# A change to a kernel

A Trainium2 kernel in raw Bass. Each change is traced through the code before it is run; then its result is given, and at the end why.

## The inputs

From the reference program:

~~~python
kernel_name = 'mk_decoder_postln_d2_seqx_r8_4d0361'
~~~

The reference program's inputs, by name, type and shape:

~~~text
x: float32 [4, 256, 128]
ctx_1024: float32 [4, 256, 128]
L0_attn_Wq: float32 [128, 1024]
L0_attn_bq: float32 [1024]
L0_attn_Wk: float32 [128, 1024]
L0_attn_bk: float32 [1024]
L0_attn_Wv: float32 [128, 1024]
L0_attn_bv: float32 [1024]
L0_attn_Wo: float32 [1024, 128]
L0_attn_bo: float32 [128]
L0_xattn_Wq: float32 [128, 1024]
L0_xattn_Wkv: float32 [128, 2048]
L0_xattn_Wo: float32 [1024, 128]
L0_xattn_null_kv: float32 [2, 64]
L0_xattn_q_scale: float32 [64]
L0_xattn_k_scale: float32 [64]
L0_xattn_ln_in_g: float32 [128]
L0_xattn_ln_in_b: float32 [128]
L0_xattn_ln_ctx_g: float32 [128]
L0_xattn_ln_ctx_b: float32 [128]
L0_xattn_ln_out_g: float32 [128]
L0_xattn_ln_out_b: float32 [128]
L0_ffn_ln1_g: float32 [128]
L0_ffn_ln1_b: float32 [128]
L0_ffn_ln2_g: float32 [128]
L0_ffn_ln2_b: float32 [128]
L0_ffn_Wq: float32 [128, 128]
L0_ffn_bq: float32 [128]
L0_ffn_Wk: float32 [128, 128]
L0_ffn_bk: float32 [128]
L0_ffn_Wv: float32 [128, 128]
L0_ffn_bv: float32 [128]
L0_ffn_Wp: float32 [128, 128]
L0_ffn_bp: float32 [128]
L0_ffn_gate_W: float32 [128, 8]
L0_ffn_gate_b: float32 [8]
L0_ffn_exp_W1: float32 [8, 128, 512]
L0_ffn_exp_b1: float32 [8, 512]
L0_ffn_exp_W2: float32 [8, 512, 128]
L0_ffn_exp_b2: float32 [8, 128]
L1_attn_Wq: float32 [128, 128]
L1_attn_bq: float32 [128]
L1_attn_Wk: float32 [128, 128]
L1_attn_bk: float32 [128]
L1_attn_Wv: float32 [128, 128]
L1_attn_bv: float32 [128]
L1_ffn_w1_w: float32 [512, 128]
L1_ffn_w1_s: float32 [512]
L1_ffn_w2_w: float32 [512, 128]
L1_ffn_w2_s: float32 [512]
L1_ffn_h1_w: float32 [512, 512]
L1_ffn_h1_s: float32 [512]
L1_ffn_h2_w: float32 [512, 512]
L1_ffn_h2_s: float32 [512]
L1_ffn_w3_w: float32 [128, 512]
L1_ffn_w3_s: float32 [128]
~~~

## The kernel

This version passes the check below. Parts that the changes do not touch are left out, as marked.

~~~python
from contextlib import ExitStack
import concourse.bass as bass
from concourse import mybir
F32 = mybir.dt.float32
BF16 = mybir.dt.bfloat16
I32 = mybir.dt.int32
U32 = mybir.dt.uint32
ALU = mybir.AluOpType
ACT = mybir.ActivationFunctionType
AX = mybir.AxisListType
B, S, D = 4, 256, 128
P = 128
NC = B * S // P
CB = S // P
H, A = 16, 64
PAIRS = H // 2
HD = D // H
E, FF = 8, 4 * D
FILL = [(16, 1), (17, 5), (18, 3), (19, 7), (20, 8), (21, 8), (22, 4)]
MORE, TILES, REGION, PACKED = 7, 15, 512, 8192
PACK = 2 * FF + FF // 128 + D
ND = 7
YS = 15
ROW = D + 4
ROWS_T = E * REGION + (MORE + 1) * P
ARENA = 40000
FC = FF // P
LN_EPS = 1e-5
NORM_EPS = 1e-12
MASKED = 1e30
COLS = {}
# ... lines 32 to 36 left out
NCOLS = sum(w for _, w in COLS.values())
ROWS = {}
# ... lines 39 to 41 left out
NROWS = sum(w for _, w in ROWS.values())
class Chain:
    def __init__(self, eng, sem):
        self.eng, self.sem, self.n = eng, sem, 0
    def done(self, ins):
        self.n += 1
        ins.then_inc(self.sem, 1)
    def mark(self, ins):
        self.done(ins)
        return self.n
    def after(self, mark):
        self.eng.wait_ge(self.sem, mark)
    def step(self, ins):
        self.done(ins)
        self.eng.wait_ge(self.sem, self.n)
def decoder(nc, t):
    ctx = ExitStack()
    with ctx:
        def sb(name, shape, dt=F32):
            return ctx.enter_context(nc.sbuf_tensor(name, shape, dt))
        def sem(name):
            return ctx.enter_context(nc.semaphore(name))
        RING = 4
        ring = ctx.enter_context(nc.psum_tensor("ring", [P, RING, 512], F32))
        ptb = ctx.enter_context(nc.psum_tensor("ptb", [P, CB, 512], F32))
        obank = ctx.enter_context(nc.psum_tensor("obank", [P, 512], F32))
        misc = ctx.enter_context(nc.psum_tensor("misc", [P, 512], F32))
# ... lines 69 to 72 left out
        ident = sb("ident", [P, P])
        CONSTS = [-0.5, LN_EPS, float(A) ** 0.5, -float(A) ** 0.5]
# ... lines 75 to 82 left out
        def col(name, i=0, lo=0, hi=P):
            o = COLS[name][0] + i
            return cols[lo:hi, o:o + 1]
        def row(name):
            o, w = ROWS[name]
            return rows[:, o:o + w]
        def rowb(name, n):
            return row(name).unsqueeze(1).broadcast_to([P, n, ROWS[name][1]])
# ... lines 91 to 94 left out
        xs_dram = [nc.dram_tensor("xs%d" % i, (ROWS_T, ROW), F32, kind="Internal").ap() for i in range(2)]
        yt_dram = [nc.dram_tensor("yt%d" % i, (1 + 2 * S * CB + ROWS_T, D), F32, kind="Internal").ap() for i in range(2)]
# ... lines 97 to 107 left out
        def take(shape):
            lo, n = taken[0], 1
            for d in shape[1:]:
                n *= d
            taken[0] += n
            assert taken[0] <= ARENA
            names = "abcd"[:len(shape) - 1]
            return arena[0:shape[0], lo:lo + n].rearrange(f"p ({' '.join(names)}) -> p {' '.join(names)}",
                                                          **dict(zip(names, shape[1:])))
# ... lines 117 to 146 left out
        def ln_stats(ch, src, n):
            for i in range(n):
                ins = nc.vector.bn_stats(st[:, i, :], src(i))
            ch.step(ins)
            for i in range(n):
                ins = nc.vector.bn_aggr(mv[:, i, :], st[:, i, :])
            return ins
        def ln_power(ch, n):
            ch.step(nc.gpsimd.tensor_tensor(veps[:, 0:n], mv[:, 0:n, 1], const[:, 1, 0:n], ALU.add))
            return nc.gpsimd.tensor_tensor(rstd[:, 0:n], veps[:, 0:n], half[:, 0:n], ALU.pow)
        TL = 3
        NP = 2 * B * PAIRS
        STEPS = NP + 2 * TL + 8
# ... lines 160 to 198 left out
        def nulls(b, q):
            o = 4 * q
            return ssn[:, b % 2, o:o + 4].rearrange("p (c h) -> p c h", c=CB)
        cst, ring_done, ring_free = sem("cst"), sem("ring_done"), sem("ring_free")
# ... lines 203 to 217 left out
        def pool_ln(pool, ch, n, dst, src):
            i = n % 2
            pool.wait_ge(var_ready, n + 1)
            ch.step(nc.gpsimd.tensor_tensor(lve[:, :], lmv[:, i, :, 1], const[:, 1, 0:CB], ALU.add))
            ch.step(nc.gpsimd.tensor_tensor(lrs[:, i, :], lve[:, :], half[:, 0:CB], ALU.pow))
            for c in range(CB):
                ins = nc.gpsimd.tensor_scalar(dst[:, c, :], src[:, c, :], lmv[:, i, c, 0:1], lrs[:, i, c:c + 1], ALU.subtract, ALU.mult)
            return ins
        G = 4
        NG = H // G
        NGR = B * NG
        CT = 1
        PR = 3
        VW = 32
        RG = P // G
        SW = P + S
        TU = 3
# ... lines 235 to 241 left out
        DYN = taken[0]
        pr = take([P, PR, G, SW])
        prT = [take([P, G, CB, S]) for i in range(2)]
        oN, oTn = take([P, 2, CB, D]), take([P, 2, S])
        nmax, nrs = take([P, NGR, 8]), take([P, NGR, 8])
        x1 = take([P, 2, CB, D])
        lmv2, lve2, lrs2 = take([P, B, CB, 2]), take([P, B, CB]), take([P, B, CB])
        ARENA_TOP = taken[0]
# ... lines 250 to 264 left out
        FIRST = -3
        C_AT = NP + 1
        OVER = NP - 1
        CSTEPS = NGR + CT + 6
        c_head, c_tail, c_dve = [{s: [] for s in range(FIRST, CSTEPS)} for i in range(3)]
        for b in range(B):
            s0 = NG * b
            end = s0 + NG + CT + 2
            if b >= 2:
                (c_head[5] if b == 2 else c_tail[9]).append(("CX", b))
            c_tail[-1 if b == 1 else s0 - 2].append(("QK", b))
            c_head[s0].append(("V", b))
            c_head[end].append(("OT", b))
            c_tail[end].append(("OUT", b))
            c_dve[end + 1].append(("hat", b))
            c_tail[end + 1].append(("X2", b))
            c_head[end + 2].append(("GATE", b))
            c_head[end + 3].append(("RANK", b))
        (c_ring_done, c_ring_free, c_max, c_pt_done, c_pt_free, c_pt_act, c_o_done, c_o_free, c_ones, kz_pool,
         c_var, c_rstd, c_xhat, c_dve_steps, c_pool_steps) = map(sem, [
             "c_ring_done", "c_ring_free", "c_max", "c_pt_done", "c_pt_free", "c_pt_act", "c_o_done", "c_o_free", "c_ones", "kz_pool",
              "c_var", "c_rstd", "c_xhat", "c_dve_steps", "c_pool_steps"])
        KZ_AT = {-1: 0, 2: 1, 7: 2, 11: 3}
        ring_at, misc_at = {}, {}
        def count_narrow(s):
            for e in c_head[s]:
                misc_at[e] = len(misc_at)
            if 0 <= s - CT - 2 < NGR:
                misc_at["tr", s - CT - 2] = len(misc_at)
            for e in c_tail[s]:
                misc_at[e] = len(misc_at)
        for s in range(STEPS):
            if s < NP:
                misc_at["pair", s] = len(misc_at)
            if 1 <= s <= NP:
                for h in range(2):
                    ring_at["S", s - 1, h] = len(ring_at)
            for e in misc_extras[s]:
                misc_at[e] = len(misc_at)
# ... lines 304 to 309 left out
        U = 2 * TILES
        HT = NC // 2
        HB = B // 2
        def tile_of(u):
            hf, i = u // TILES, u % TILES
            return (hf, i, None) if i < E else (hf, i, MORE * hf + i - E)
        def expert_w(u):
            hf, i, n = tile_of(u)
            w = M_st[:, i, :] if n is None else M_dy[n % ND][:, :]
            return w[:, 0:FF], w[:, FF:2 * FF].rearrange("p (h d) -> p h d", d=D), w[:, 2 * FF:2 * FF + FC], w[:, 2 * FF + FC:PACK]
        def unit(n):
            return TILES * (n // MORE) + E + n % MORE
        PIECES = [
# ... lines 323 to 338 left out
        ORDER = []
# ... lines 340 to 347 left out
        FILLED = n
        def ln_chunks(e):
            kind, n, k = e
            return range(HT * n + k, HT * n + k + 1) if kind == "ln_f" else range(CB * n, CB * n + CB)
        def unit_x(u):
            hf, i, n = tile_of(u)
            return xst[:, hf, i, :] if n is None else xdy[n % ND][:, :]
        def scatters(u):
            return 16 * (u // YS + 1)
# ... lines 357 to 369 left out
        def xbank(e):
            return (obank, misc)[x_at[e] % 2]
        def x_freed(e):
            return x_free[x_at[e] % 2], x_at[e] // 2 + 1
        taken[0] = 0
        NT = B * (B + 1) // 2
# ... lines 376 to 395 left out
        with nc.Block() as block:
            @block.sync
            def _(sp):
# ... lines 399 to 427 left out
                def tokens(hf):
                    sp.wait_ge(scattered[hf], 16 * 2 * HT)
                    sp.dma_start(xst[:, hf, :, :], xs_dram[hf][0:E * REGION, :].rearrange("(e r) d -> r e d", r=REGION)[0:P]).then_inc(xs_in[hf], 16)
                def listed_tile(n):
                    hf, i = n // MORE, n % MORE
                    v = sp.value_load(listed[0:1, hf, i:i + 1], min_val=0, max_val=(E - 1) * PACKED + ROWS_T - P)
                    return (v >> 13).with_bounds(min_val=0, max_val=E - 1), (v & (PACKED - 1)).with_bounds(min_val=0, max_val=ROWS_T - P)
                def expert(n, e, row_):
                    hf, k = n // MORE, n % ND
                    if n >= ND:
                        u = unit(n - ND)
                        sp.wait_ge(y_slot[u % YS], scatters(u))
                    sp.dma_start(xdy[k][:, :], xs_dram[hf][bass.ds(row_, P), :]).then_inc(loadD[k], 16)
                    sp.dma_start(M_dy[k][:, :], t["M_pack"][bass.ds(e, 1)].rearrange("o p f -> (o p) f")).then_inc(loadD[k], 16)
                def results(hf):
                    for u in range(TILES * hf + TILES - YS, TILES * hf + TILES):
                        sp.wait_ge(y_slot[u % YS], scatters(u))
                    if hf:
                        sp.wait_ge(combined, HB)
                    sp.dma_start(gath[:, :, :, :].rearrange("p j k d -> p j (k d)"),
                                 yt_dram[hf][1:1 + 2 * S * CB, :].rearrange("(j p k) d -> p j (k d)", p=P, k=2)).then_inc(gathered, 16)
                tokens(0)
                sp.wait_ge(list_ready, 1)
                where = [listed_tile(n) for n in range(MORE)]
                sp.wait_ge(c_o_done, NGR)
                for n in range(MORE):
                    expert(n, *where[n])
# ... lines 455 to 469 left out
            def _(act):
                act.dma_start(cols[:, :], t["cols"]).then_inc(loadC, 16)
                act.dma_start(A_wk[:, 0:2 * P], t["A_wk"][:, 0:2 * P]).then_inc(load_first, 16)
                act.wait_ge(cst, 3)
                nc.scalar.activation(scrap[:, :], const[:, 0, 0:1], ACT.Exp)
                act.wait_ge(consts_ready, 1)
                def from_narrow(extras):
                    for e in extras:
# ... lines 478 to 481 left out
                        if kind == "QK":
                            if b >= 2:
                                act.wait_ge(kz_pool, 2 * (b - 1))
                            nc.scalar.activation(kTc[:, b % 2, :], misc[:, S:2 * S], ACT.Identity, bias=col("C_bk"))
                            ins = nc.scalar.activation(qTc[:, b % 2, :], misc[:, 0:S], ACT.Identity, bias=col("C_bq"),
                                                       scale=-float(HD) ** -0.5)
                        elif kind == "V":
                            if b >= 2:
                                act.wait_ge(c_o_done, NG * (b - 1))
                            ins = nc.scalar.copy(vtn[:, b % 2, :, :, 0:HD], misc[:, 0:S].rearrange("p (c h d) -> p c h d", c=CB, d=HD))
                        elif kind == "OT":
                            ins = nc.scalar.activation(oTn[:, b % 2, :], misc[:, 0:S], ACT.Identity, bias=col("C_bv"))
                        elif kind == "CX":
                            ins = nc.scalar.activation(xn_all[:, b * S:(b + 1) * S], misc[:, 0:S], ACT.Identity, bias=col("C_ln1_b"),
                                                       scale=col("C_ln1_g"))
                        elif kind == "X2":
                            ins = nc.scalar.activation(xn_all[:, b * S:(b + 1) * S], misc[:, 0:S], ACT.Identity, bias=col("C_ln2_b"),
                                                       scale=col("C_ln2_g"))
                        elif kind == "RANK":
                            n = (CB + b % 2) * E
                            ins = nc.scalar.copy(ranks[:, 0:n], misc[:, 0:n])
                        else:
                            ins = nc.scalar.copy(logits[:, CB * b:CB * b + CB, :], misc[:, 0:CB * E].rearrange("p (c e) -> p c e", c=CB))
                        ins.then_inc(misc_free, 1)
                def narrow_step(s):
                    from_narrow(c_head[s])
                    if 0 <= s < NGR:
                        if s >= PR:
                            act.wait_ge(c_pt_done, TU * (s - PR + 1))
                        for r in range(G):
                            if r % 2 == 0:
                                act.wait_ge(c_max, 2 * s + r // 2 + 1)
                            nc.scalar.activation(pr[:, s % PR, r, 0:P], ring[:, r, 0:P], ACT.Exp, bias=nmax[:, s, r:r + 1], scale=-1.0)
                            nc.scalar.activation(pr[:, s % PR, r, P:SW], ring[:, r, P:SW], ACT.Exp, bias=nmax[:, s, G + r:G + r + 1],
                                                 scale=-1.0).then_inc(c_ring_free, 1)
                    if CT <= s < NGR + CT:
                        g = s - CT
                        n = TU * g + 2
                        act.wait_ge(c_pt_done, n + 1)
                        if g >= 2:
                            act.wait_ge(c_o_done, g - 1)
                        nc.scalar.copy(prT[g % 2][:, 2:4, :, P:S].rearrange("p h k q -> p (h k) q"),
                                       ptb[:, n % 2, :].rearrange("p (h q) -> p h q", q=P)).then_inc(c_pt_act, 1)
                    if CT < s <= NGR + CT:
                        g = s - CT - 1
                        act.wait_ge(c_o_done, g + 1)
                        if g >= 2:
                            act.wait_ge(misc_done, misc_at["tr", g - 2] + 1)
                        nc.scalar.copy(oT4[g % 2][:, :], obank[:, 0:S]).then_inc(c_o_free, 1)
                    from_narrow(c_tail[s])
                def tail_step(e):
                    kind, u, i = e
                    if kind == "gate":
                        act.wait_ge(gap_ready, HB * (u + 1))
                        nc.scalar.activation(e2[:, HT * u:HT * u + HT], gap[:, HT * u:HT * u + HT], ACT.Exp).then_inc(e2_ready, 1)
                    elif kind == "exp":
                        act.wait_ge(d_arg, u + 1)
                        s3 = sc[:, u * (u + 1) // 2:(u + 1) * (u + 2) // 2, :]
                        nc.scalar.activation(s3, s3, ACT.Exp, scale=float(HD) ** -0.5).then_inc(d_exp, 1)
                    elif kind in ("T_c", "T_d", "T_e") and (u >= HB or kind == "T_e"):
                        act.wait_ge(x_done, x_at[e] + 1)
# ... lines 543 to 563 left out
                    elif kind == "gated":
                        n = t_ring_at["gated", u, i, 0]
                        act.wait_ge(t_ring_done, n + 1)
                        nc.scalar.activation(f_a[:, u, i, :], ring[:, n % RING, :], ACT.Silu, scale=col("F_s1", i)).then_inc(silu_ready, 1)
                    elif kind in ("hid1", "hid2"):
                        n = t_ring_at[kind, u, i]
                        dst, s = (f_b, "F_h1") if kind == "hid1" else (f_a, "F_h2")
                        act.wait_ge(t_ring_done, n + 1)
                        nc.scalar.activation(dst[:, u, i, :], ring[:, n % RING, :], ACT.Gelu, scale=col(s, i)).then_inc(t_ring_free, 1)
                def weighted_sums(k):
                    act.wait_ge(o_done, k)
# ... lines 575 to 587 left out
                def null_weights(s):
                    for kind, b, r in misc_extras[s]:
                        if kind == "pnT":
                            act.wait_ge(misc_done, misc_at[kind, b, r] + 1)
                            nc.scalar.copy(pnT[0:H, :], misc[0:H, 0:S]).then_inc(misc_free, 1)
# ... lines 593 to 654 left out
                    if s - C_AT >= FIRST:
                        narrow_step(s - C_AT)
                for s in range(STEPS - C_AT, CSTEPS):
                    narrow_step(s)
                    for e in fill.get(s, []):
                        tail_step(e)
                for e in ORDER[FILLED:]:
                    tail_step(e)
            @block.tensor
            def _(pe):
                def ring_bank(key):
                    n = ring_at[key]
                    if n >= RING:
                        pe.wait_ge(ring_free, n - RING + 1)
                    return ring[:, n % RING, :]
                def misc_bank(key):
                    if misc_at[key]:
                        pe.wait_ge(misc_free, misc_at[key])
                pe.wait_ge(load_first, 48)
                def t_bank(key):
                    n = t_ring_at[key]
                    if n >= RING:
                        pe.wait_ge(t_ring_free, n - RING + 1)
                    else:
                        pe.wait_ge(mid_free, U)
                        pe.wait_ge(tile_free, U)
                    return ring[:, n % RING, :]
                def narrow_tiles(g, u):
                    n = TU * g + u
                    if u == 0:
                        pe.wait_ge(c_ring_free, G * (g + 1))
                    if g == 0 and u < 2:
                        pe.wait_ge(pt_free, CB * NP)
                    elif u == 1:
                        pe.wait_ge(c_pt_act, g)
                    else:
                        pe.wait_ge(c_pt_free, 2 * g + u // 2)
                    for k in range(4):
                        r, lo = (k, 0) if u == 0 else (2 * (u - 1) + k // 2, P + k % 2 * P)
                        ins = nc.tensor.transpose(ptb[:, n % 2, k * P:(k + 1) * P], pr[:, g % PR, r, lo:lo + P], ident[:, :])
                    ins.then_inc(c_pt_done, 1)
                def mask(g, r):
                    if g >= 1:
                        pe.wait_ge(c_ring_free, G * (g - 1) + r + 1)
                    nc.tensor.matmul(ring[:, r, :].rearrange("p (k q) -> p k q", q=S)[:, :, 0:P], identb[:, :], causal[:, :], start=True,
                                     stop=False, skip_group_check=True)
                def narrow_extra(e, s):
# ... lines 702 to 710 left out
                    for c in range(CB):
# ... lines 712 to 735 left out
                        elif kind == "RANK":
                            if c == 0:
                                pe.wait_ge(sel_ready, b + 1)
                                nc.tensor.matmul(misc[:, 0:CB * E], tri[:, :], picked[:, CB * b:CB * b + CB, :], start=True, stop=False,
                                                 skip_group_check=True)
                                ins = nc.tensor.matmul(misc[:, E:2 * E], ones[:, :], picked[:, CB * b, :], start=False, stop=True,
                                                       skip_group_check=True)
                            elif b % 2:
                                for j in (CB * b - 2, CB * b - 1):
                                    nc.tensor.matmul(misc[:, 0:CB * E].rearrange("p (c e) -> p c e", c=CB), ones[:, :],
                                                     picked[:, j, :].unsqueeze(1).broadcast_to([P, CB, E]), start=False, stop=True,
                                                     skip_group_check=True)
                                for j in range(4):
                                    ins = nc.tensor.matmul(misc[:, CB * E:(CB + 1) * E], ones[:, :], picked[:, CB * b - 2 + j, :], start=j == 0,
                                                           stop=j == 3, skip_group_check=True)
                    ins.then_inc(misc_done, 1)
                def narrow_scores(s):
                    if 0 <= s < NGR:
                        b, q = s // NG, s % NG
                        pe.wait_ge(kz_pool, 2 * b + q // 2 + 1)
                        if s == 0:
                            pe.wait_ge(ring_free, len(ring_at))
                        for r in range(0 if s == 0 else 2, G):
                            mask(s, r)
                        for c, cols_c in enumerate((slice(0, P), slice(P, SW))):
                            for r in range(G):
                                lanes = slice(RG * r, RG * (r + 1))
                                ins = nc.tensor.matmul(ring[:, r, cols_c], qTc[lanes, b % 2, c * P:(c + 1) * P], kzn[lanes, b % 2, q, 0:(c + 1) * P],
                                                       start=False, stop=True, skip_group_check=True)
                                if c:
                                    ins.then_inc(c_ring_done, 1)
                def narrow_step(s):
                    if s:
                        narrow_scores(s)
                    for e in c_head[s]:
                        narrow_extra(e, s)
                    if CT < s <= NGR + CT:
                        g = s - CT - 1
                        b, q = g // NG, g % NG
                        pe.wait_ge(c_pt_free, 2 * (g + 1))
                        pe.wait_ge(c_pt_act, g + 1)
                        pe.wait_ge(misc_free, misc_at["V", b] + 1)
                        pe.wait_ge(c_ones, 1)
                        if g >= 1:
                            pe.wait_ge(c_o_free, g)
                        else:
                            pe.wait_ge(o_free, NP + TL)
                        for kc in range(CB):
                            for j in range(G):
                                ins = nc.tensor.matmul(obank[VW * j:VW * j + VW, kc * P:S], vtn[:, b % 2, kc, G * j + q, :],
                                                       prT[g % 2][:, j, kc, kc * P:S], start=kc == 0, stop=True, skip_group_check=True)
                        ins.then_inc(c_o_done, 1)
                    if 0 <= s - CT - 2 < NGR:
                        g = s - CT - 2
                        pe.wait_ge(c_o_free, g + 1)
                        pe.wait_ge(misc_free, misc_at["tr", g])
                        for c in range(CB):
                            ins = nc.tensor.transpose(misc[:, c * P:(c + 1) * P], oT4[g % 2][:, c * P:(c + 1) * P], ident[:, :])
                        ins.then_inc(misc_done, 1)
                    if CT <= s < NGR + CT:
                        narrow_tiles(s - CT, 0)
                        narrow_tiles(s - CT, 1)
                    for e in c_tail[s]:
                        narrow_extra(e, s)
                    if 0 <= s < NGR - 1:
                        mask(s + 1, 0)
                        mask(s + 1, 1)
                    if CT <= s < NGR + CT:
                        narrow_tiles(s - CT, 2)
                def turn(u):
                    hf, i, n = tile_of(u)
                    if u == 0:
                        pe.wait_ge(c_ring_free, G * NGR)
                    else:
                        pe.wait_ge(tile_free, u)
                    if n is None:
                        pe.wait_ge(xs_in[hf], 16)
                    else:
                        pe.wait_ge(loadD[n % ND], 32 * (n // ND + 1))
                    nc.tensor.transpose(ring[:, 3, 0:P], unit_x(u)[:, 0:D], ident[:, :]).then_inc(tile_done, 1)
                def tail_step(e):
                    kind, u, i = e
                    if e in x_at:
                        if x_at[e] >= 2:
                            pe.wait_ge(x_free[x_at[e] % 2], x_at[e] // 2)
                        else:
                            pe.wait_ge(c_o_free, NGR)
                            pe.wait_ge(misc_free, len(misc_at))
                        bank = xbank(e)
# ... lines 825 to 861 left out
                    elif kind == "out":
# ... lines 863 to 866 left out
                        else:
                            pe.wait_ge(c_pt_free, 2 * NGR)
                            pe.wait_ge(c_pt_act, NGR)
                        for hc in range(FC):
                            ins = nc.tensor.matmul(ptb[:, u % 2, 0:D], mid[u % 3][:, hc, :], w2[:, hc, :], start=hc == 0, stop=hc == FC - 1)
                        ins.then_inc(out_done, 1)
                    elif kind == "gated":
# ... lines 874 to 877 left out
                        for w, weights in enumerate((F_w1, F_w2)):
                            nc.tensor.matmul(t_bank(("gated", hf, i, w)), weights[:, i * P:(i + 1) * P], xn_all[:, hf * 512:(hf + 1) * 512],
                                             start=True, stop=True).then_inc(t_ring_done, 1)
                    elif kind in ("hid1", "hid2"):
                        hf = u
# ... lines 883 to 904 left out
                def pair(s):
                    bb, q = s // PAIRS, s % PAIRS
                    misc_bank(("pair", s))
                    if s == 2:
                        pe.wait_ge(loadW["A_wq"], 16)
                        pe.wait_ge(loadW["A_wk"], 16)
                    if s == PAIRS - 4:
                        pe.wait_ge(loadX, 16)
                    if bb < B:
                        xb = xTa[:, bb * S:(bb + 1) * S]
                        nc.tensor.matmul(misc[:, 0:S], A_wq[:, q * P:(q + 1) * P], xb, start=True, stop=True)
                        ins = nc.tensor.matmul(misc[:, S:2 * S], A_wk[:, q * P:(q + 1) * P], xb, start=True, stop=True)
                    else:
                        if q == 0:
                            pe.wait_ge(khat_ready, 4 * (bb - B + 1))
                        for c in range(CB):
                            ins = nc.tensor.transpose(misc[:, c * P:(c + 1) * P], ktok[(bb - B) % 3][:, c, q * P:(q + 1) * P], ident[:, :])
                    ins.then_inc(misc_done, 1)
                for s in range(STEPS):
                    if s == C_AT:
                        narrow_scores(0)
                    if s < 3:
                        pair(s)
                    if 1 <= s <= NP:
                        g = s - 1
                        bb, q = g // PAIRS, g % PAIRS
                        pe.wait_ge(misc_free, misc_at["pair", g] + 1)
                        qs = qT[g % 2][:, :] if bb < B else qT_all[bb % 2][:, q, :]
                        banks = [ring_bank(("S", g, h)) for h in range(2)]
                        for c in range(CB):
                            for h, rows_h in enumerate((slice(0, A), slice(A, P))):
                                ins = nc.tensor.matmul(banks[h][:, c * S:(c + 1) * S], qs[rows_h, c * P:(c + 1) * P], kT[g % 2][rows_h, :],
                                                       start=True, stop=True)
                                if c == CB - 1:
                                    ins.then_inc(ring_done, 1)
                    if 3 <= s < NP:
                        pair(s)
                    if TL <= s < NP + TL:
                        g = s - TL
                        pe.wait_ge(norm_done, g + 1)
                        if g == 0:
                            pe.wait_ge(cst, 2)
                        for c in range(CB):
                            if g >= 1:
                                pe.wait_ge(pt_free, CB * (g - 1) + c + 1)
                            for k in range(4):
                                ins = nc.tensor.transpose(ptb[:, c, k * P:(k + 1) * P],
                                                          probs[g % 4][:, c, k // 2, (k % 2) * P:(k % 2 + 1) * P], ident[:, :])
                            ins.then_inc(pt_done, 1)
                    if 1 <= s <= NP + TL:
# ... lines 955 to 972 left out
                    for e in ring_extras[s]:
                        kind, b, r = e
                        c, hf = r // 2, r % 2
                        if kind == "K":
# ... lines 977 to 980 left out
                            nc.tensor.matmul(ring_bank(e), cn_all[:, j * P:(j + 1) * P], B_wkv[:, hf * 512:(hf + 1) * 512], start=True,
                                             stop=True).then_inc(ring_done, 1)
                        elif kind == "Q":
                            pe.wait_ge(loadW["B_wq"], 16)
# ... lines 985 to 1049 left out
            def _(dve):
# ... lines 1051 to 1058 left out
                def ln_begin(src):
                    i = lns[0] % 2
                    for c in range(CB):
                        ins = nc.vector.bn_stats(lst[:, c, :], src[:, c, :])
                    ch.step(ins)
                    for c in range(CB):
                        ins = nc.vector.bn_aggr(lmv[:, i, c, :], lst[:, c, :])
                    ins.then_inc(var_ready, 1)
                    lns[0] += 1
# ... lines 1068 to 1085 left out
                def place(b, free):
                    js = slice(CB * b, CB * b + CB)
                    dve.wait_ge(misc_free, free)
                    t_ch.step(nc.vector.tensor_tensor(here[:, :, :], ranks[:, 0:CB * E].rearrange("p (c e) -> p c e", c=CB),
                                                      iof[:, E:2 * E].unsqueeze(1).broadcast_to([P, CB, E]), ALU.add))
                    t_ch.step(nc.vector.tensor_tensor(placed[:, :, :, :], here[:, :, :].unsqueeze(2).broadcast_to([P, CB, 2, E]),
                                                      chosen[:, js, :, :], ALU.mult))
                    t_ch.step(nc.vector.tensor_reduce(posf[:, :, :], placed[:, :, :, :], AX.X, ALU.add))
                    nc.vector.tensor_copy(posi[:, js, :], posf[:, :, :]).then_inc(pos_ready, 1)
# ... lines 1095 to 1113 left out
                def gate(hf):
                    js = slice(HT * hf, HT * hf + HT)
                    dve.wait_ge(e2_ready, hf + 1)
                    t_ch.step(nc.vector.tensor_scalar(wa[:, js, 0], e2[:, js], 1.0, None, ALU.add))
                    t_ch.step(nc.vector.reciprocal(w01[:, js, 0], wa[:, js, 0]))
                    t_ch.step(nc.vector.tensor_tensor(w01[:, js, 1], w01[:, js, 0], e2[:, js], ALU.mult))
                def combine(b):
                    dve.wait_ge(gathered, 16 * (b // HB + 1))
                    for k in range(2):
                        for c in range(CB):
                            j = CB * b + c
                            x = x_res[:, j, :]
                            ins = nc.vector.scalar_tensor_tensor(x, gath[:, j % HT, k, :], w01[:, j, k:k + 1], x, ALU.mult, ALU.add)
                        t_ch.step(ins)
                    dve.sem_inc(combined, 1)
                def half_begin(f):
                    for j in ln_chunks(f):
                        ins = nc.vector.bn_stats(st[:, j, :], x_res[:, j, :])
                    t_ch.step(ins)
                    for j in ln_chunks(f):
                        ins = nc.vector.bn_aggr(mv[:, j, :], st[:, j, :])
                    ins.then_inc(t_var, 1)
                def half_end(f):
                    dve.wait_ge(t_rstd, ln_at[f] + 1)
                    for j in ln_chunks(f):
                        nc.vector.tensor_scalar(x_res[:, j, :], x_res[:, j, :], mv[:, j, 0:1], rstd[:, j:j + 1], ALU.subtract, ALU.mult)\
                            .then_inc(t_hat, 1)
                def scores(i):
                    n, t0 = i + 1, i * (i + 1) // 2
                    s3 = sc[:, t0:t0 + n, :]
                    q = qkv[:, i, :, 0:D].unsqueeze(1).broadcast_to([P, n, CB, D])
                    t_ch.step(nc.vector.tensor_tensor(prod[:, 0:n, :, :], qkv[:, 0:n, :, D:2 * D], q, ALU.mult))
                    t_ch.step(nc.vector.tensor_reduce(s3, prod[:, 0:n, :, :].rearrange("p j c (h d) -> p j (c h) d", d=HD), AX.X, ALU.add))
                    t_ch.step(nc.vector.tensor_reduce(smax[:, i, :], s3.rearrange("p j x -> p x j"), AX.X, ALU.max))
                    nc.vector.tensor_tensor(s3, s3, smax[:, i, :].unsqueeze(1).broadcast_to([P, n, CB * H]), ALU.subtract).then_inc(d_arg, 1)
                def mix(i):
                    dve.wait_ge(d_exp, i + 1)
                    n, t0 = i + 1, i * (i + 1) // 2
                    s3, ss = sc[:, t0:t0 + n, :], ssum[:, i, :]
                    t_ch.step(nc.vector.tensor_reduce(ss, s3.rearrange("p j x -> p x j"), AX.X, ALU.add))
                    t_ch.step(nc.vector.tensor_scalar(ss, ss, 1.0, None, ALU.add))
                    t_ch.step(nc.vector.reciprocal(ss, ss))
                    t_ch.step(nc.vector.tensor_tensor(s3, s3, ss.unsqueeze(1).broadcast_to([P, n, CB * H]), ALU.mult))
                    v = qkv[:, 0:n, :, :].rearrange("p j c x -> p (j c) x")[:, :, 2 * D:3 * D].rearrange("p j (h d) -> p j h d", d=HD)
                    pb = s3.rearrange("p j (c h) -> p (j c) h", c=CB).unsqueeze(3).broadcast_to([P, CB * n, H, HD])
                    t_ch.step(nc.vector.tensor_tensor(prod[:, 0:n, :, :].rearrange("p j c (h d) -> p (j c) h d", d=HD), v, pb, ALU.mult))
                    if n == 4:
                        t_ch.step(nc.vector.tensor_tensor(prod[:, 0:2, :, :], prod[:, 2:4, :, :], prod[:, 0:2, :, :], ALU.add))
                    if n == 3:
                        t_ch.step(nc.vector.tensor_tensor(prod[:, 0, :, :], prod[:, 2, :, :], prod[:, 0, :, :], ALU.add))
                    if n >= 2:
                        t_ch.step(nc.vector.tensor_tensor(prod[:, 0, :, :], prod[:, 1, :, :], prod[:, 0, :, :], ALU.add))
                    xb = x_res[:, CB * i:CB * i + CB, :]
                    t_ch.step(nc.vector.tensor_tensor(xb, prod[:, 0, :, :], xb, ALU.add))
                def narrow_maxima(s):
                    if 0 <= s < NGR:
                        for r in (0, 2):
                            dve.wait_ge(c_ring_done, G * s + r + 2)
                            nc.vector.tensor_reduce(nmax[:, s, r:r + 2], ring[:, r:r + 2, 0:P], AX.X, ALU.min)
                            nc.vector.tensor_reduce(nmax[:, s, G + r:G + r + 2], ring[:, r:r + 2, P:SW], AX.X, ALU.min).then_inc(c_max, 1)
                def narrow_step(s):
                    if s:
                        narrow_maxima(s)
                    for kind, b in c_head[s]:
                        if kind == "RANK":
                            place(b, misc_at[kind, b] + 1)
                    if 0 <= s - CT - 2 < NGR:
                        g = s - CT - 2
                        b, q = g // NG, g % NG
                        prod4 = misc[:, 0:S].rearrange("p (c h v) -> p c h v", c=CB, v=VW)
                        rs = nrs[:, g, :].rearrange("p (c h) -> p c h", c=CB)
                        dve.wait_ge(misc_done, misc_at["tr", g] + 1)
                        c_ch.step(nc.vector.reciprocal(rs, prod4[:, :, :, HD]))
                        if b >= 2 and q == 0:
                            dve.wait_ge(misc_done, misc_at["OT", b - 2] + 1)
                        nc.vector.tensor_tensor(oN[:, b % 2, :, :].rearrange("p c (h j d) -> p c h j d", j=G, d=HD)[:, :, :, q, :],
                                                prod4[:, :, :, 0:HD], rs.unsqueeze(3).broadcast_to([P, CB, G, HD]), ALU.mult)\
                            .then_inc(misc_free, 1)
                    for kind, b in c_dve[s]:
                        dve.wait_ge(c_rstd, b + 1)
                        if b >= 2:
                            dve.wait_ge(scattered[0], 16 * 2 * HT)
                        for c in range(CB):
                            n = 4 * (b % 2) + 2 * c
                            ins = nc.vector.tensor_scalar(hat[:, n:n + 2, 0:D], x1[:, b % 2, c, :].unsqueeze(1).broadcast_to([P, 2, D]), lmv2[:, b, c, 0:1], lrs2[:, b, c:c + 1],
                                                          ALU.subtract, ALU.mult)
                        ins.then_inc(c_xhat, 1)
                    if CT <= s < NGR + CT:
                        g = s - CT
                        if g >= 2:
                            dve.wait_ge(c_o_done, g - 1)
                        for u, dst in enumerate((prT[g % 2][:, :, 0, 0:P], prT[g % 2][:, 0:2, :, P:S].rearrange("p h k q -> p (h k) q"))):
                            n = TU * g + u
                            dve.wait_ge(c_pt_done, n + 1)
                            nc.vector.tensor_copy(dst, ptb[:, n % 2, :].rearrange("p (h q) -> p h q", q=P)).then_inc(c_pt_free, 1)
                    for e in c_tail[s]:
                        kind, b = e
                        if kind == "OUT":
                            dve.wait_ge(misc_done, misc_at[e] + 1)
                            xb, y = x_res[:, CB * b:CB * b + CB, :], ys[0]
                            nc.vector.tensor_tensor(y[:, :, :], misc[:, 0:CB * D].rearrange("p (c d) -> p c d", c=CB),
                                                    rowb("C_bp", CB), ALU.add).then_inc(misc_free, 1)
                            dve.wait_ge(misc_free, misc_at[e] + 1)
                            c_ch.step(nc.vector.tensor_tensor(x1[:, b % 2, :, :], y[:, :, :], xb, ALU.add))
                            for c in range(CB):
                                ins = nc.vector.bn_stats(st[:, c, :], x1[:, b % 2, c, :])
                            c_ch.step(ins)
                            for c in range(CB):
                                ins = nc.vector.bn_aggr(lmv2[:, b, c, :], st[:, c, :])
                            ins.then_inc(c_var, 1)
                            nc.vector.tensor_tensor(xb, x1[:, b % 2, :, :], xb, ALU.add)
                    for kind, b in c_head[s]:
                        if kind == "GATE":
                            pick(b, misc_at[kind, b] + 1)
                        elif kind == "RANK" and b % 2:
                            tile_list(b // 2)
                def tail_step(e):
# ... lines 1231 to 1270 left out
                    elif kind == "gated":
# ... lines 1272 to 1274 left out
                        a = f_a[:, u, i, :]
                        nc.vector.scalar_tensor_tensor(a, ring[:, n % RING, :], col("F_s2", i), a, ALU.mult, ALU.mult).then_inc(t_ring_free, 2)
                def from_misc(s):
                    for e in misc_extras[s]:
# ... lines 1279 to 1314 left out
                def untransposed(g):
                    if g >= 2:
                        dve.wait_ge(o_done, g + TL - 1)
                    for c in range(CB):
                        dve.wait_ge(pt_done, CB * g + c + 1)
                        nc.vector.tensor_copy(probsT[g % 2][:, :, :, c * P:(c + 1) * P].rearrange("p h k q -> p (h k) q"),
                                              ptb[:, c, :].rearrange("p (k q) -> p k q", q=P)).then_inc(pt_free, 1)
                for s in range(STEPS):
# ... lines 1323 to 1357 left out
                    def normalise(k):
                        if norm:
                            a = probs[g % 4][:, k // 2, k % 2, :]
                            ins = nc.vector.tensor_scalar(a, a, rsum[:, i, q, k // 2, k % 2:k % 2 + 1], None, ALU.mult)
                            if k == 3:
                                ins.then_inc(norm_done, 1)
# ... lines 1364 to 1390 left out
                    for e in dve_extras[s]:
# ... lines 1392 to 1419 left out
                        elif kind == "null_key":
                            dve.wait_ge(null_prod, 1)
                            nc.vector.tensor_reduce(wnull[:, :], wtmp, AX.X, ALU.add).then_inc(null_ready, 1)
                        elif kind == "ksum":
                            n = 4 * b + r
                            o = (r // 2) * H + (r % 2) * (H // 2)
                            dve.wait_ge(ksq_ready, n + 1)
                            if b >= 1 and r == 0:
                                dve.wait_ge(khat_ready, 4 * b)
                            nc.vector.tensor_reduce(kss[:, o:o + H // 2], ksq[:, r, :, :], AX.X, ALU.add).then_inc(ksum_part, 1)
                            if r == 3:
                                dve.wait_ge(ksum_part, n + 1)
# ... lines 1432 to 1459 left out
            def _(pool):
                nc.gpsimd.memset(ident[:, :], 0.0).then_inc(cst, 1)
                pool.wait_ge(cst, 1)
                nc.gpsimd.affine_select(out=ident[:, :], in_=ident[:, :], compare_op=ALU.not_equal, fill=1.0,
                                        base=0, pattern=[[-1, P]], channel_multiplier=1).then_inc(cst, 1)
                for k, value in enumerate(CONSTS):
                    nc.gpsimd.memset(const[:, k, :], value).then_inc(cst, 1)
                pool.wait_ge(cst, 2 + len(CONSTS))
                ch = Chain(pool, wide_pool)
                pool.wait_ge(loadA, 48)
# ... lines 1470 to 1509 left out
                def narrow_step(s):
                    if s in KZ_AT:
                        b = KZ_AT[s]
                        pool.wait_ge(misc_free, misc_at["QK", b] + 1)
                        if b >= 2:
                            pool.wait_ge(c_ring_done, G * NG * (b - 1))
                        for j in (0, 2):
                            nc.gpsimd.tensor_tensor(kzn[:, b % 2, j:j + 2, :], kTc[:, b % 2, :].unsqueeze(1).broadcast_to([P, 2, S]),
                                                    gmask[:, j:j + 2].unsqueeze(2).broadcast_to([P, 2, S]), ALU.mult).then_inc(kz_pool, 1)
                    for kind, b in c_tail[s]:
                        if kind == "OUT":
                            pool.wait_ge(c_var, b + 1)
                            c_ch.step(nc.gpsimd.tensor_tensor(lve2[:, b, :], lmv2[:, b, :, 1], const[:, 1, 0:CB], ALU.add))
                            nc.gpsimd.tensor_tensor(lrs2[:, b, :], lve2[:, b, :], half[:, 0:CB], ALU.pow).then_inc(c_rstd, 1)
                    for kind, b in c_head[s]:
                        if kind != "RANK":
                            continue
                        pool.wait_ge(pos_ready, b + 1)
                        if b == 0:
                            pool.wait_ge(zeroed, 64)
                        for j in range(CB * b, CB * b + CB):
                            for k in range(2):
                                nc.gpsimd.indirect_dma_start(xs_dram[b // HB], bass.IndirectOffsetOnAxis(posi[:, j, k:k + 1], 0),
                                                             hat[:, 2 * (j % 4) + k, :], None)\
                                    .then_inc(scattered[b // HB], 16)
# ... lines 1535 to 1562 left out
                for s in range(STEPS):
# ... lines 1564 to 1566 left out
                            def flat(x):
                                return x[:, b % 2, :, :, :].rearrange("p a c h -> p (a c h)")
# ... lines 1569 to 1573 left out
                    if s == C_AT:
                        pool.wait_ge(norm_done, NP)
                        c_ch.step(nc.gpsimd.memset(vtn[:, :, :, :, HD:], 0.0))
                        nc.gpsimd.memset(vtn[:, :, :, :, HD], 1.0).then_inc(c_ones, 1)
                    if 1 <= s <= OVER:
                        lns += after_out(s - 1)
# ... lines 1580 to 1643 left out
def kernel(**inputs):
# ... lines 1645 to 1650 left out
    for name, a in layout(inputs).items():
        arrays[f"in_{name}_dram"] = a
        t[name] = nc.dram_tensor(f"in_{name}_dram", a.shape, _mybir.dt.from_np(a.dtype), kind="ExternalInput").ap()
    t["out"] = nc.dram_tensor("out_0_dram", (B * S, D), _mybir.dt.float32, kind="ExternalOutput").ap()
# ... lines 1655 to 1658 left out
~~~

## The check

Each version is built for the chip and then run in the instruction-level simulator with its race detector on. The run must end, and the outputs must be finite and agree with the reference within bounds. A version can fail by a data race, a semaphore race, a deadlock, NaN or inf, wrong values, a read of memory that it has not written, or a refusal by the build. The simulator fills memory that was never written with NaN and refuses most reads of bytes that still belong to an earlier tile.

## Change 1, to the kernel above

~~~diff
--- before.py
+++ after.py
@@ -280,9 +280,9 @@
             c_tail[end + 1].append(("X2", b))
             c_head[end + 2].append(("GATE", b))
             c_head[end + 3].append(("RANK", b))
-        (c_ring_done, c_ring_free, c_max, c_pt_done, c_pt_free, c_pt_act, c_o_done, c_o_free, c_ones, kz_pool,
+        (c_ring_first, c_ring_done, c_ring_free, c_max, c_pt_done, c_pt_free, c_pt_act, c_o_done, c_o_free, c_ones, kz_pool,
          c_var, c_rstd, c_xhat, c_dve_steps, c_pool_steps) = map(sem, [
-             "c_ring_done", "c_ring_free", "c_max", "c_pt_done", "c_pt_free", "c_pt_act", "c_o_done", "c_o_free", "c_ones", "kz_pool",
+             "c_ring_first", "c_ring_done", "c_ring_free", "c_max", "c_pt_done", "c_pt_free", "c_pt_act", "c_o_done", "c_o_free", "c_ones", "kz_pool",
               "c_var", "c_rstd", "c_xhat", "c_dve_steps", "c_pool_steps"])
         KZ_AT = {-1: 0, 2: 1, 7: 2, 11: 3}
         ring_at, misc_at = {}, {}
@@ -508,10 +508,12 @@
                     if 0 <= s < NGR:
                         if s >= PR:
                             act.wait_ge(c_pt_done, TU * (s - PR + 1))
+                        act.wait_ge(c_max, 3 * s + 1)
+                        for r in range(G):
+                            nc.scalar.activation(pr[:, s % PR, r, 0:P], ring[:, r, 0:P], ACT.Exp, bias=nmax[:, s, r:r + 1], scale=-1.0)
                         for r in range(G):
                             if r % 2 == 0:
-                                act.wait_ge(c_max, 2 * s + r // 2 + 1)
-                            nc.scalar.activation(pr[:, s % PR, r, 0:P], ring[:, r, 0:P], ACT.Exp, bias=nmax[:, s, r:r + 1], scale=-1.0)
+                                act.wait_ge(c_max, 3 * s + r // 2 + 2)
                             nc.scalar.activation(pr[:, s % PR, r, P:SW], ring[:, r, P:SW], ACT.Exp, bias=nmax[:, s, G + r:G + r + 1],
                                                  scale=-1.0).then_inc(c_ring_free, 1)
                     if CT <= s < NGR + CT:
@@ -762,8 +764,7 @@
                                 lanes = slice(RG * r, RG * (r + 1))
                                 ins = nc.tensor.matmul(ring[:, r, cols_c], qTc[lanes, b % 2, c * P:(c + 1) * P], kzn[lanes, b % 2, q, 0:(c + 1) * P],
                                                        start=False, stop=True, skip_group_check=True)
-                                if c:
-                                    ins.then_inc(c_ring_done, 1)
+                                ins.then_inc(c_ring_done if c else c_ring_first, 1)
                 def narrow_step(s):
                     if s:
                         narrow_scores(s)
@@ -1167,9 +1168,10 @@
                     t_ch.step(nc.vector.tensor_tensor(xb, prod[:, 0, :, :], xb, ALU.add))
                 def narrow_maxima(s):
                     if 0 <= s < NGR:
+                        dve.wait_ge(c_ring_first, G * (s + 1))
+                        nc.vector.tensor_reduce(nmax[:, s, 0:G], ring[:, :, 0:P], AX.X, ALU.min).then_inc(c_max, 1)
                         for r in (0, 2):
                             dve.wait_ge(c_ring_done, G * s + r + 2)
-                            nc.vector.tensor_reduce(nmax[:, s, r:r + 2], ring[:, r:r + 2, 0:P], AX.X, ALU.min)
                             nc.vector.tensor_reduce(nmax[:, s, G + r:G + r + 2], ring[:, r:r + 2, P:SW], AX.X, ALU.min).then_inc(c_max, 1)
                 def narrow_step(s):
                     if s:
~~~

### Trace

1. The diff, hunk by hunk.
 - Semaphore list: adds `c_ring_first` at the head of both the name tuple and the string list.
 - ScalarE `narrow_step`: one wait on `c_max` at `3 * s + 1`, four Exp over `ring[:, r, 0:P]`, then four Exp over `ring[:, r, P:SW]` with waits at `3 * s + r // 2 + 2`. Touches `ring`, `pr`, `nmax`, `c_max`, `c_ring_free`.
 - TensorE `narrow_scores`: every score matmul now increments, `c_ring_first` for c = 0 and `c_ring_done` for c = 1.
 - VectorE `narrow_maxima`: one `tensor_reduce` over `ring[:, :, 0:P]` into `nmax[:, s, 0:G]` after `c_ring_first`, then two reductions over `P:SW` as before. `c_max` rises by 3 per step instead of 2.

2. Semaphore list. The tuple gains one name at the front and the list one string at the front, so all other names keep their strings: 16 names against 16 strings. Whether the semaphore limit is approached cannot be totalled, since other lists are left out; the growth is one.

3. Counts of `c_ring_first` and `c_ring_done`. With G = 4 and NGR = 16, step s adds 4 to each.
 - s = 0: `c_ring_first` reaches 4, and VectorE waits `G * (s + 1)` = 4.
 - s = 7: 32 against 32. s = 15: 64 against 64.
 - `c_ring_done` still rises only for c = 1: the waits 4s+2 and 4s+4 mean r = 0,1 and r = 2,3 as before. GpSimd's `G * NG * (b - 1)` (16 at b = 2) keeps its meaning.

 One engine increments each of them. The counts agree.

4. Counts of `c_max`. VectorE adds 3 per step: after step s the total is 3s+3.
 - s = 0: ScalarE waits 1, then 2 (r = 0), then 3 (r = 2).
 - s = 7: 22, 23, 24. s = 15: 46, 47, 48, the final total.

 The first value of each triple follows the `0:G` reduction, the second the columns G to G+1 of `nmax`, the third G+2 to G+3. Each bias is thus written before its Exp reads it. Any further reader of `c_max` in the left-out lines is not visible.

5. Does the release of a bank still cover both reads? `c_ring_free` is on the `P:SW` Exp, the later of the two for a bank on ScalarE, whose queue is strict FIFO. `mask(s + 1, r)` waits for 4s+r+1. At s = 0, r = 0 that is 1, met after all four first-half Exps and the bank 0 second-half Exp. The VectorE reads of bank 0 precede it through `c_max`. For bank 1 the value is 2, by the same chain. Nothing overwrites scores too early.

6. Can the new waits form a cycle? TensorE does not wait between c = 0 and c = 1; VectorE waits on TensorE; ScalarE waits on VectorE; the masks wait on ScalarE. The old direction of the chain is unchanged, so no ring appears here.

7. The layout of `ring`. It is `[P, RING, 512]` F32: 512 × 4 = 2048 bytes per r, so `ring[:, r, :]` is exactly one PSUM bank. Columns 0:128 hold the c = 0 product, columns 128:384 the c = 1 product, both in the same bank r. The stationary operand has 128 columns, so each write covers all 128 partitions, hence all four quadrants.

8. What TensorE does at the moment of the new read. For s = 1 the order is c = 0 on r = 0,1,2,3, then c = 1 on r = 0,1,2,3, with nothing between. The fourth c = 0 matmul raises `c_ring_first` to 8. The next instruction is the matmul into `ring[:, 0, P:SW]`, 256 columns of bank 0, followed by banks 1, 2, 3.

9. What VectorE does at the same moment. `dve.wait_ge(c_ring_first, G * (s + 1))` passes at 8, and `tensor_reduce(nmax[:, s, 0:G], ring[:, :, 0:P], ...)` reads banks 0, 1, 2 and 3 over all partitions. Is there a wait that keeps TensorE out of these banks meanwhile? TensorE's only waits in `narrow_scores` are at its top (`kz_pool`, `ring_free`, and those in `mask`), all before c = 0. Is there one that holds VectorE until c = 1 is complete? The `c_ring_done` waits now come after the reduction. So the read of bank r and the c = 1 write to bank r have no order.

10. Does the disjointness of the columns excuse it? The Trainium skill's PSUM page says that two engines on one bank × quadrant at once raise `PSUM_COLLISION`, also when they touch disjoint columns of it, and that guarding must go by bank, not by address. In the old code the first-half reduction came after `c_ring_done` at 4s+r+2, when both products of banks r and r+1 were complete; the removed line ordering took that with it. The overlap is not a corner case either: the c = 1 stream over four banks starts right behind the increment that releases the reader.

11. Further exposures of the same kind. ScalarE, released at `c_max` = 3s+1, reads `ring[:, r, 0:P]` for r = 0..3 without any wait on `c_ring_done`; c = 1 writes to banks 2 and 3 may still be in flight. VectorE's second reduction over banks 0,1 columns `P:SW` is also unordered with ScalarE's first-half Exps of the same banks: a read pair in one bank, which the same page counts as a collision too.

12. Operand legality. The reduction reads a single PSUM tensor over four banks along X, 4 × 128 into 4 columns of `nmax` in SBUF. VectorE may read fp32 PSUM. `nmax` has 8 columns per group; 0:4 and 4:8 are filled as before. `pr` slot s % 3 is still guarded by `c_pt_done`. Accumulation is unaffected: each bank's mask, with `start=True`, precedes its c = 0 matmul.

13. Weighing. Counts, bias values, slot reuse and progress all hold. The fault is the unordered same-bank access of VectorE against TensorE at the very first narrow step, and it exists on every schedule since no semaphore orders the pair. The values themselves would be plausible, as the columns are disjoint, so the forecast is a stop by the race check on a PSUM bank conflict rather than wrong numbers.

Verdict before the run: it fails with a data race (chance of passing: 6 in 100).

### Result

The version failed with a data race.

~~~text
PsumBankConflict: PSUM bank conflict (core 0): DVE READ(ring) and the earlier PE WRITE(ring) both use PSUM bank 0, partitions 0-31, and nothing orders them: the earlier instruction is PE instruction #1453 and engine DVE is only synchronized with PE instructions through #1452.
Prior Instruction I-4460 :  PE Matmult out=[dt.float32@ring_set+128:[[2048, 128], [1, 256]]] in=[dt.float32@arena_set+1024:[[40160, 32], [1, 256]], dt.float32@arena_set+128:[[40160, 32], [1, 128]]] start_tensor_calc=False stop_tensor_calc=True tile_size=(32, 128) tile_position=(0, 0)  update:S[c_ring_done]++1
Current Instruction I-7679 : DVE TensorReduce wait:S[c_ring_first]>=4 out=[dt.float32@arena_set+15360:[[40160, 128], [1, 4]]] in=[dt.float32@ring_set:[[2048, 128], [512, 4], [1, 128]]] op=AluOpType.min axis=AxisListType.X  update:S[c_max]++1
~~~

## Why change 1 failed

Another version passed the same check. Against the failing version (the hunks that bear on the fault; 3 others are left out):

~~~diff
--- before.py
+++ after.py
@@ -508,12 +508,10 @@
                     if 0 <= s < NGR:
                         if s >= PR:
                             act.wait_ge(c_pt_done, TU * (s - PR + 1))
-                        act.wait_ge(c_max, 3 * s + 1)
-                        for r in range(G):
-                            nc.scalar.activation(pr[:, s % PR, r, 0:P], ring[:, r, 0:P], ACT.Exp, bias=nmax[:, s, r:r + 1], scale=-1.0)
                         for r in range(G):
                             if r % 2 == 0:
-                                act.wait_ge(c_max, 3 * s + r // 2 + 2)
+                                act.wait_ge(c_max, 2 * s + r // 2 + 1)
+                            nc.scalar.activation(pr[:, s % PR, r, 0:P], ring[:, r, 0:P], ACT.Exp, bias=nmax[:, s, r:r + 1], scale=-1.0)
                             nc.scalar.activation(pr[:, s % PR, r, P:SW], ring[:, r, P:SW], ACT.Exp, bias=nmax[:, s, G + r:G + r + 1],
                                                  scale=-1.0).then_inc(c_ring_free, 1)
                     if CT <= s < NGR + CT:
@@ -764,7 +767,8 @@
                                 lanes = slice(RG * r, RG * (r + 1))
                                 ins = nc.tensor.matmul(ring[:, r, cols_c], qTc[lanes, b % 2, c * P:(c + 1) * P], kzn[lanes, b % 2, q, 0:(c + 1) * P],
                                                        start=False, stop=True, skip_group_check=True)
-                                ins.then_inc(c_ring_done if c else c_ring_first, 1)
+                                if c:
+                                    ins.then_inc(c_ring_done, 1)
                 def narrow_step(s):
                     if s:
                         narrow_scores(s)
@@ -1168,10 +1174,9 @@
                     t_ch.step(nc.vector.tensor_tensor(xb, prod[:, 0, :, :], xb, ALU.add))
                 def narrow_maxima(s):
                     if 0 <= s < NGR:
-                        dve.wait_ge(c_ring_first, G * (s + 1))
-                        nc.vector.tensor_reduce(nmax[:, s, 0:G], ring[:, :, 0:P], AX.X, ALU.min).then_inc(c_max, 1)
                         for r in (0, 2):
                             dve.wait_ge(c_ring_done, G * s + r + 2)
+                            nc.vector.tensor_reduce(nmax[:, s, r:r + 2], ring[:, r:r + 2, 0:P], AX.X, ALU.min)
                             nc.vector.tensor_reduce(nmax[:, s, G + r:G + r + 2], ring[:, r:r + 2, P:SW], AX.X, ALU.min).then_inc(c_max, 1)
                 def narrow_step(s):
                     if s:
~~~

The change releases VectorE's first-half reduction on `c_ring_first`, which the c = 0 matmuls raise. At s = 0 the wait is `G * (s + 1)` = 4, met by the fourth c = 0 matmul. The next TensorE instruction is the c = 1 matmul into `ring[:, 0, P:SW]`, with no wait before it. VectorE meanwhile reads `ring[:, :, 0:P]`, banks 0 to 3. The message names this pair: PE #1453, output at `ring_set+128` with `update:S[c_ring_done]++1`, against the TensorReduce with `wait:S[c_ring_first]>=4`; DVE is synchronized only through #1452, the last c = 0 matmul.

The columns are disjoint, but one `ring` row is 512 fp32, one whole bank. The rule, from the message and the Trainium skill's PSUM page, is that order is needed by bank and quadrant, not by address.

The repair drops `c_ring_first` and puts the `0:P` reduction back behind `dve.wait_ge(c_ring_done, G * s + r + 2)`, when both products of banks r and r+1 are complete; `c_max` returns to two per step. That cures the fault. The three other hunks are not printed.

A chip would be exposed too: the same page measures TensorE writes against VectorE reads at disjoint columns raising `PSUM_COLLISION`, with readers mostly getting wrong data.

The trace in hindsight. Steps 8 to 10 decided it, and the message names that pair at bank 0, at s = 0 where steps 8 and 9 took s = 1. Recounted: 4, 32 and 64 for `c_ring_first`, and 1 to 3, 22 to 24 and 46 to 48 for `c_max`, hold.

Step 7 holds too: the stationary operand `qTc[lanes, b % 2, c * P:(c + 1) * P]` has 128 columns, and the message's `[2048, 128]` confirms an output of 128 partitions. 

Step 11's ScalarE reads against c = 1 writes, and VectorE against ScalarE, are not in the message, which reports one conflict only. The passing version has neither, since `c_max` there follows `c_ring_done` and both reductions of a pair of banks. Steps 2 and 4 left the semaphore total and other `c_max` readers open; the version was built and reached the simulator, so the build did not refuse the total, but the result does not settle the other readers.

To carry over. When a wait on PSUM results is moved earlier by splitting a completion semaphore, check whether the producer still has later writes to the same bank and quadrant, even in other columns; the reader must be ordered after those, or those after the reader.
